# A change to a kernel

A Trainium2 kernel in raw Bass. Each change is traced through the code before it is run; then its result is given, and at the end why.

## The inputs

From the reference program:

~~~python
kernel_name = 'mk_macaron_d1_jaxref_r4_5ff95c'
~~~

The reference program's inputs, by name, type and shape:

~~~text
L0_attn_x: float32 [4, 2048, 256]
L0_attn_W_q: float32 [256, 256]
L0_attn_W_k: float32 [256, 256]
L0_attn_W_v: float32 [256, 256]
L0_attn_W_g: float32 [256, 256]
L0_attn_W_o: float32 [256, 256]
L0_attn_log_decay: float32 [256]
L0_ffn_norm_g: float32 [256]
L0_ffn_norm_b: float32 [256]
L0_ffn_slot_g: float32 [256]
L0_ffn_slot_b: float32 [256]
L0_ffn_scale: float32 [1]
L0_ffn_slot_embeds: float32 [16, 64, 256]
L0_ffn_Wg: float32 [16, 256, 512]
L0_ffn_bg: float32 [16, 512]
L0_ffn_Wu: float32 [16, 256, 512]
L0_ffn_bu: float32 [16, 512]
L0_ffn_Wd: float32 [16, 512, 256]
L0_ffn_bd: float32 [16, 256]
~~~

## The kernel

This version passes the check below. Parts that the changes do not touch are left out, as marked.

~~~python
import math
from collections import namedtuple
from contextlib import ExitStack
import concourse.bass as bass
from concourse import mybir
F32 = mybir.dt.float32
F32R = mybir.dt.float32r
ALU = mybir.AluOpType
ACT = mybir.ActivationFunctionType
AX_X = mybir.AxisListType.X
P = 128
B, T, D = 4, 2048, 256
E, S, F = 16, 64, 512
CHUNK = 32
EPS = 1e-5
KD = D // P
KF = F // P
SL = E * S
NSC = SL // P
GT = 4
GN = GT * P
NG = T // GN
BANK = 512
HB = SL // BANK
DMA = 16
AT_SLOTS = 34624
AT_ROW_MAX = AT_SLOTS + 4 * KD * SL * B
AT_LOGITS = AT_ROW_MAX + 4 * B * NG * GT
AT_EXP = AT_LOGITS + 4 * NG * NSC * GN
AT_PARTS = AT_EXP + 4 * NSC * GN + 28672
AT_SMALL = AT_PARTS + 32768
LOGITS_GROUP = 4 * NSC * GN
class Scope:
# ... lines 34 to 36 left out
    def sb(self, name, shape, dt=F32):
        return self.ctx.enter_context(self.nc.sbuf_tensor(self.tag + name, shape, dt))
    def ps(self, name, shape):
        return self.ctx.enter_context(self.nc.psum_tensor(self.tag + name, shape, F32))
    def sem(self, name):
        self.named[name] = self.nc.alloc_semaphore(self.tag + name)
        self.sems.append(self.named[name])
        return self.named[name]
# ... lines 45 to 48 left out
class Stage:
    def __init__(self, al, tag):
        self.al, self.tag, self.named = al, tag, {}
    def sb(self, name, shape, offset, dt=F32):
        return self.al.nc.alloc_sbuf_tensor_at(self.al.tag + self.tag + name, shape, dt, offset=offset)
    def row(self, offset, *tensors):
        made = []
        for name, shape, dt in tensors:
            made.append(self.sb(name, shape, offset, dt))
            offset += -(-4 * math.prod(shape[1:]) // 32) * 32
        return made
    def sem(self, name):
        self.named[name] = self.al.sem(self.tag + name)
        return self.named[name]
# ... lines 63 to 69 left out
def pool_wait(pool, c, sem, value, col=0):
    pool.wait_ge(sem, value)
    pool.tensor_tensor(c["pool_carrier"][:, col:col + 1], c["minus_half"][:, 0:1], c["minus_half"][:, 0:1], ALU.add)
def token_places(al, tag):
    st = Stage(al, tag)
    place = AT_EXP + 4 * NSC * GN
    xin = st.row(place, *((f"xin{i}", [P, GT, D], F32) for i in range(2)))
    xT_hi = st.row(place + 12288, *((f"xT_hi{i}", [P, KD, GN], F32R) for i in range(2)))
    xT_lo = st.row(place + 20480, *((f"xT_lo{i}", [P, KD, GN], F32R) for i in range(2)))
    stats0, stats1, mv0, mv1, var_eps0, var_eps1, rstd0, rstd1 = st.row(
# ... lines 80 to 82 left out
def first_tokens(al, c, tag, tk, x_in, banks):
    x_g = x_in.rearrange("b (g p t) d -> (b g) p t d", g=NG, t=GT)
    loaded = [al.sem(f"{tag}loaded{i}") for i in range(2)]
    stats_done, mv_done, var_done, rstd_done, xn_done, tr_done, hi_done, lo_done = (
        al.sem(tag + n) for n in ("stats_done", "mv_done", "var_done", "rstd_done", "xn_done", "tr_done", "hi_done", "lo_done"))
    def load(sp, i):
        sp.dma_start(tk.xin[i][:, :, :], x_g[i]).then_inc(loaded[i], DMA)
    def all_loaded(sp):
        for s in loaded:
            sp.wait_ge(s, DMA)
    def statistics(dve):
        dve.wait_ge(loaded[0], DMA)
        for t in range(GT):
            dve.bn_stats(tk.stats[0][:, t, :], tk.xin[0][:, t, :]).then_inc(stats_done, 1)
        dve_wait(dve, c, stats_done, GT)
        for t in range(GT):
            dve.bn_aggr(tk.mv[0][:, t, :], tk.stats[0][:, t, :]).then_inc(mv_done, 1)
    def scale(pool):
        pool_wait(pool, c, mv_done, GT)
        pool.tensor_scalar(tk.var_eps[0][:, :], tk.mv[0][:, :, 1], 1.0 + EPS, EPS * EPS, ALU.mult, ALU.add).then_inc(var_done, 1)
        pool.wait_ge(var_done, 1)
        pool.tensor_tensor(tk.rstd[0][:, :], tk.var_eps[0][:, :], c["minus_half"][:, 0:GT], ALU.pow).then_inc(rstd_done, 1)
    def normalize(dve):
        dve.wait_ge(rstd_done, 1)
        dve.wait_ge(mv_done, GT)
        for t in range(GT):
            dve.tensor_scalar(tk.xin[0][:, t, :], tk.xin[0][:, t, :], tk.mv[0][:, t, 0:1], tk.rstd[0][:, t:t + 1],
                              ALU.subtract, ALU.mult).then_inc(xn_done, 1)
    def transpose(pe):
        pe.wait_ge(xn_done, GT)
        for k in range(KD):
            for t in range(GT):
                mm = pe.transpose(banks[k][:, t * P:(t + 1) * P], tk.xin[0][:, t, k * P:(k + 1) * P], c["ident"][:, :])
            mm.then_inc(tr_done, 1)
    def hi(act):
        for k in range(KD):
            act.wait_ge(tr_done, k + 1)
            act.activation(tk.xT_hi[0][:, k, :], banks[k][:, :], ACT.Copy).then_inc(hi_done, 1)
    def lo(dve, k):
# ... lines 122 to 128 stand in the diff
        columns, both = al.sb("columns", [P, 2, KD]), al.sb("both", [P, 2, KD])
        gains, offsets, scaled_gain = al.sb("gains", [P, KD]), al.sb("offsets", [P, KD]), al.sb("scaled_gain", [P, KD])
        shift_all = al.sb("shift_all", [P, 1])
        plain, weights = al.sb("plain", [P, KD, SL]), al.sb("weights", [P, KD, SL])
        bias_rows = al.sb("bias_rows", [E * KF, 2, P])
        stats, mv = al.sb("stats", [P, NSC, 6]), al.sb("mv", [P, NSC, 2])
        var_eps, rstd = al.sb("var_eps", [P, NSC]), al.sb("rstd", [P, NSC])
        banks = [al.ps(f"bank{i}", [P, BANK]) for i in range(8)]
        tr, tokens_tr, small = banks[0:KD * HB], banks[KD * HB:KD * HB + KD], banks[KD * HB + KD]
        ps_shift = banks[KD * HB + KD + 1]
# ... lines 139 to 141 left out
        stats_done, mv_done, var_done, rstd_done = (al.sem(n) for n in ("stats_done", "mv_done", "var_done", "rstd_done"))
        emb_done, shift_mm, all_out, shift_done = (al.sem(n) for n in ("emb_done", "shift_mm", "all_out", "shift_done"))
# ... lines 144 to 149 stand in the diff
        block = ctx.enter_context(nc.Block())
        def half_of(n):
            h, k = units[n]
            return k, slice(h * BANK, (h + 1) * BANK)
        @block.sync
        def _(sp):
# ... lines 156 to 161 stand in the diff
                             (c["shift"][:, :], "norm_b")):
                sp.dma_start(place.unsqueeze(2), prm[v].rearrange("(k p a) -> p k a", p=P, a=1),
                             allow_slow_non_contiguous=True).then_inc(columns_loaded, DMA)
# ... lines 165 to 171 stand in the diff
            pool.memset(c["ones"][:, :], 1.0).then_inc(const_done, 1)
            pool.memset(c["minus_half"][:, :], -0.5).then_inc(const_done, 1)
            pool.memset(c["ident"][:, :], 0.0).then_inc(ident_zero, 1)
# ... lines 175 to 180 stand in the diff
            pool.wait_ge(const_done, 3)
            pool.tensor_tensor(rstd[:, :], var_eps[:, :], c["minus_half"][:, 0:NSC], ALU.pow).then_inc(rstd_done, 1)
            tokens.scale(pool)
            pool.wait_ge(columns_loaded, 5 * DMA)
            pool.tensor_scalar(scaled_gain[:, :], c["gain"][:, :], scale[:, 0:1], 0.0, ALU.mult, ALU.add).then_inc(gain_step, 1)
            pool.wait_ge(gain_step, 1)
            pool.tensor_tensor(gains[:, :], scaled_gain[:, :], columns[:, 0, :], ALU.mult).then_inc(gain_step, 1)
# ... lines 188 to 193 stand in the diff
                k, half = half_of(n)
                dve.wait_ge(plain_done, n + 1)
                dve.tensor_scalar(weights[:, k, half], plain[:, k, half], gains[:, k:k + 1], offsets[:, k:k + 1],
                                  ALU.mult, ALU.add).then_inc(weights_done, 1)
# ... lines 198 to 202 left out
            for t in range(NSC):
                if t % PER == 0:
                    dve.wait_ge(emb_loaded[t // PER], DMA)
                dve.bn_stats(stats[:, t, :], emb[:, t, :]).then_inc(stats_done, 1)
# ... lines 207 to 213 stand in the diff
                dve.tensor_scalar(emb[:, t, :], emb[:, t, :], mv[:, t, 0:1], rstd[:, t:t + 1],
                                  ALU.subtract, ALU.mult).then_inc(emb_done, 1)
            tokens.normalize(dve)
# ... lines 217 to 224 left out
            dve.tensor_scalar(shift_all[:, :], ps_shift[:, NSC:NSC + 1], 1.0, None, ALU.mult).then_inc(all_out, 1)
            dve.wait_ge(all_out, 1)
            dve.tensor_scalar(c["slot_shift"][:, :], ps_shift[:, 0:NSC], shift_all[:, 0:1], scale[:, 0:1],
                              ALU.add, ALU.mult).then_inc(shift_done, 1)
# ... lines 229 to 234 stand in the diff
                    mm = pe.transpose(tr[n][:, j * P:(j + 1) * P], emb[:, h * (BANK // P) + j, k * P:(k + 1) * P],
                                      c["ident"][:, :])
# ... lines 237 to 244 left out
            for sc in range(NSC + 1):
                if sc % (NSC // HB) == 0 and sc < NSC:
                    pe.wait_ge(plain_done, KD * (sc // (NSC // HB) + 1))
                for k in range(KD):
                    mm = pe.matmul(ps_shift[:, sc:sc + 1], plain[:, k, sc * P:(sc + 1) * P] if sc < NSC else c["ones"][:, :],
                                   both[:, 1 if sc == NSC else 0, k:k + 1], start=k == 0, stop=k == KD - 1)
# ... lines 251 to 256 stand in the diff
                act.activation(plain[:, k, half], tr[n][:, :], ACT.Copy).then_inc(plain_done, 1)
            for n in range(KD * HB):
# ... lines 259 to 264 left out
def route_stage(c, al, tk, banks, experts, x_in, x_stored, slots, neg_row_max, logits_dram, xn_dram, inv_dram):
# ... lines 266 to 268 left out
    xin, xT_hi, xT_lo, stats, mv, var_eps, rstd = tk
# ... lines 270 to 280 left out
    minus_mean, offset = (minus_mean0, minus_mean1), (offset0, offset1)
    xT = al.sb("xT", [P, KD, GN], AT_SMALL + 2048)
# ... lines 283 to 287 left out
    stats_done, mv_done, var_done, rstd_done = (al.sem(n) for n in ("stats_done", "mv_done", "var_done", "rstd_done"))
# ... lines 289 to 451 left out
    def dve_program(dve):
# ... lines 453 to 499 left out
        def normalize(i):
            dve.wait_ge(rstd_done, i + 1)
            dve.wait_ge(mv_done, GT * (i + 1))
            for t in range(GT):
                last = dve.tensor_scalar(xin[i][:, t, :], xin[i][:, t, :], mv[i][:, t, 0:1],
                                         rstd[i][:, t:t + 1], ALU.subtract, ALU.mult)
            last.then_inc(xn_done, 1)
# ... lines 507 to 599 left out
    def act_program(act):
# ... lines 601 to 605 left out
        def normalize(b, g, par, tiles=range(GT)):
            if exists(b, g, 2) and act_normalizes(b, g):
                for t in tiles:
                    if t == 0:
                        act.wait_ge(offset_done, by_act(b, g))
                    last = act.activation(xin[par][:, t, :], xin[par][:, t, :], ACT.Identity, bias=offset[par][:, t:t + 1],
                                          scale=rstd[par][:, t:t + 1])
                if t == GT - 1:
                    last.then_inc(xn_by_act, 1)
        def logits_out(b, g, i, sc, drain):
# ... lines 616 to 619 left out
            act.activation(lt[:, g, sc, :], ps_l[sc % 2][:, :], ACT.Identity,
                           bias=c["slot_shift"][:, sc:sc + 1]).then_inc(logit_out, 1)
# ... lines 622 to 745 left out
        def transpose_exp(j, g, t, fill, halves=range(HB)):
# ... lines 747 to 863 left out
def expert_stage(nc, c, al, banks, route, combine, prm, slots, eout, neg_row_max, max_rows_dram):
# ... lines 865 to 871 left out
    raw = {n: (raw0[i], raw1[i]) for i, n in enumerate("gud")}
# ... lines 873 to 884 left out
        al.sem(n) for n in ("max_hi_done", "max_lo_done", "max_tr", "max_out", "max_stored"))
# ... lines 886 to 899 left out
    def load_weights(sp, e, q):
# ... lines 901 to 987 left out
    def act_program(act):
# ... lines 989 to 995 left out
        def emit(pair, first, last):
            for q in range(2):
# ... lines 998 to 1000 left out
                for f in range(KF):
# ... lines 1002 to 1004 left out
                    act.activation(gel[q][:, f, :], ps_h[f][:, 0:R], ACT.Gelu,
                                   bias=c["biases"][:, bass.ds(e * KF + f, 1)]).then_inc(gelu_done, 1)
# ... lines 1007 to 1109 left out
def combine_stage(nc, c, al, banks, experts, x_in, x_out, logits_dram, max_rows_dram, eout, stored, following):
# ... lines 1111 to 1125 left out
    xin0, xin1, xout0, xout1 = al.row(AT_LOGITS + 2 * LOGITS_GROUP, *((n, [P, GT, D], F32) for n in ("xin0", "xin1", "xout0", "xout1")))
    xin, xout = (xin0, xin1), (xout0, xout1)
    eo = al.sb("eo", [P, 2, NSC, W], AT_SLOTS, F32R)
    max_rows = [al.sb("max_rows0", [P, GN], first_place + 16384, F32R), al.sb("max_rows1", [P, GN], AT_EXP + 16384, F32R)]
    ones = al.sb("ones", [P, P], first_place + 18432, F32R)
# ... lines 1131 to 1135 left out
    last_store_waits = stored is None
    if last_store_waits:
        stored = [al.sem(f"stored{i}") for i in range(2)]
    att = following(banks[5:7]) if following else None
# ... lines 1140 to 1155 left out
    def ahead_of(b):
        return att is not None and isinstance(b, int) and b == B - 1
# ... lines 1158 to 1166 left out
    def make_ones(pool):
        pool.memset(rd(ones[:, :]), 1.0).then_inc(ones_done, 1)
    def shift(dve, n, par, sc):
# ... lines 1170 to 1173 left out
        dve.tensor_tensor(lt[par][:, sc, :], lt[par][:, sc, :], ps_r[par][:, :], ALU.add).then_inc(shifted, 1)
    def first_shifts(dve, begin, end):
        for sc in range(begin, end):
            shift(dve, 0, 0, sc)
    def spread_max(pe, n, par, first):
# ... lines 1179 to 1181 left out
        pe.matmul(ps_r[par][:, :], ones[0:2, :], max_rows[par][0:2, :], start=True, stop=True).then_inc(max_mm, 1)
# ... lines 1183 to 1186 left out
    def sp_program(sp):
        x_g = x_in.rearrange("b (g p t) d -> (b g) p t d", g=NG, t=GT)
        y_g = x_out.rearrange("b (g p t) d -> (b g) p t d", g=NG, t=GT)
        def load_x(n, par):
            sp.dma_start(xin[par][:, :, :], x_g[n]).then_inc(x_loaded[par], DMA)
        def store(n, par):
            sp.wait_ge(finished, GT * (n + 1))
            sp.dma_start(y_g[n], xout[par][:, :, :]).then_inc(stored[par], DMA)
# ... lines 1195 to 1203 left out
        def emit(b):
            for g in range(NG):
                i = b * NG + g
                if known(b, g) >= 1:
# ... lines 1208 to 1215 stand in the diff
                    for h in range(2):
                        sp.wait_ge(lo_by_pool, len(BY_POOL) * i + (h + 1) * len(BY_POOL) // 2)
                        sp.sem_inc(half_read, 1)
# ... lines 1219 to 1224 stand in the diff
                    att.load_weights(sp, "vgo")
                    att.load_tokens(sp, 1)
        batches(sp, emit)
        store(LAST, 1)
        if att is not None:
            att.all_loaded(sp)
        if last_store_waits:
            for s in stored:
                sp.wait_ge(s, B * NG // 2 * DMA)
    def pool_program(pool):
# ... lines 1235 to 1238 left out
        def first_slot_out(sc):
            pool_wait(pool, c, experts["eout_done"], 1 + 2 * B * (sc + 1))
            pool.tensor_scalar(eo[:, 0, sc, 0:D], eout[:, 0, sc, :], 1.0, 0.0, ALU.mult, ALU.add).then_inc(eo_hi_first, 1)
# ... lines 1242 to 1250 left out
        for sc in range(NSC - 1):
            first_slot_out(sc)
        pool.wait_ge(experts["hidden_mm"], KF * (E - 1))
        def emit(b):
            for g in range(NG):
                i = b * NG + g
                for m, sc in enumerate(BY_POOL):
                    lo_part(i, g % 2, sc)
                    if known(b, g) == 0 and m == 1:
                        first_slot_out(NSC - 1)
# ... lines 1261 to 1272 stand in the diff
            dve.wait_ge(hi_done, NSC * n + sc + 1)
            dve.tensor_tensor(e_lo[:, sc, :], ps_e[BY_DVE.index(sc) % 2][:, :], rd(e_hi[:, sc, :]),
                              ALU.subtract).then_inc(lo_by_dve, 1)
        def finish(n, par, t, first):
            dve.wait_ge(mixed, GT * n + t + 1)
            dve.reciprocal(half_inv[t][:, :], ps_y[t][:, D:D + 1]).then_inc(inv_done, 1)
            if t == 0:
                dve.wait_ge(x_loaded[par], DMA * (n // 2 + 1))
                if not first:
                    dve.wait_ge(stored[par], DMA * (n // 2))
            dve.wait_ge(inv_done, GT * n + t + 1)
            dve.scalar_tensor_tensor(out=xout[par][:, t, :], in0=ps_y[t][:, 0:D], scalar=half_inv[t][:, :],
                                     in1=xin[par][:, t, :], op0=ALU.mult, op1=ALU.add).then_inc(finished, 1)
        for sc in range(NSC):
# ... lines 1287 to 1290 left out
        def emit(b):
            for g in range(NG):
                i = b * NG + g
                n = known(b, g)
                for sc in range(NSC):
# ... lines 1296 to 1301 left out
                    if sc >= NSC - 2:
                        for t in range(1) if sc == NSC - 2 else range(1, GT):
                            finish(i, g % 2, t, n < 2)
# ... lines 1305 to 1316 stand in the diff
        batches(dve, emit)
    def act_program(act):
        def slot_out_hi(b, par, sc):
            act.activation(eo[:, par, sc, 0:D], eout[:, b, sc, :], ACT.Copy).then_inc(eo_hi_done, 1)
        def exponential(n, par, sc, first):
            act.wait_ge(shifted, NSC * n + sc + 1)
            if sc in BY_DVE:
# ... lines 1324 to 1328 left out
                act.activation(ps_e[k % 2][:, :], lt[par][:, sc, :], ACT.Exp).then_inc(exp_done, 1)
            else:
                act.activation(lt[par][:, sc, :], lt[par][:, sc, :], ACT.Exp).then_inc(exp_done, 1)
# ... lines 1332 to 1344 left out
        def emit(b):
            for g in range(NG):
                i = b * NG + g
                for sc in range(NSC):
# ... lines 1349 to 1352 left out
                    if exists(b, 0, NG) and sc == TAIL - 1:
                        if g == 0 and known(b, g) > 0:
                            act.wait_ge(mixed, NT * b)
# ... lines 1356 to 1367 stand in the diff
                    for k in range(KD):
                        att.tokens_hi(act, k)
# ... lines 1370 to 1430 left out
def attention_places(al, tag):
    st = Stage(al, tag)
    after_outputs = AT_SLOTS + 2 * 4 * GT * D
    free = AT_EXP + 40960
    xout = st.row(AT_SLOTS, *((f"xout{i}", [P, GT, D], F32) for i in range(2)))
    base0, base1, xT_hi1, xT_lo1, xT1, qT, v, gate0, sc = st.row(
        after_outputs, ("base0", [P, GT, D], F32), ("base1", [P, GT, D], F32), ("xT_hi1", [P, KD, GN], F32R),
        ("xT_lo1", [P, KD, GN], F32R), ("xT1", [P, KD, GN], F32), ("qT", [P, KD, GN], F32), ("v", [P, GT, D], F32),
        ("gate0", [P, KD, GN], F32), ("sc", [P, GT, P], F32))
    raw = st.row(AT_LOGITS, *((f"raw_{n}", [P, KD, D], F32) for n in "qkvgo"))
    xin1, xT_lo0, gate1, o, o_hi, o_lo, xn1 = st.row(
        AT_LOGITS + 10240, ("xin1", [P, GT, D], F32), ("xT_lo0", [P, KD, GN], F32R), ("gate1", [P, KD, GN], F32),
# ... lines 1443 to 1508 stand in the diff
        dve.bn_stats(pl.stats[:, t, :], pl.xin[0][:, t, :]).then_inc(stats_done, 1)
        if t == GT - 1:
            dve_wait(dve, c, stats_done, GT)
            for t in range(GT):
                dve.bn_aggr(pl.mv[0][:, t, :], pl.stats[:, t, :]).then_inc(mv_done, 1)
    def scale(pool):
        pool_wait(pool, c, mv_done, GT)
        pool.tensor_scalar(pl.var_eps[:, :], pl.mv[0][:, :, 1], 1.0, EPS, ALU.mult, ALU.add).then_inc(var_done, 1)
        pool.wait_ge(var_done, 1)
        pool.tensor_tensor(pl.rstd[0][:, :], pl.var_eps[:, :], c["minus_half"][:, 0:GT], ALU.pow).then_inc(rstd_done, 1)
        pool.tensor_scalar(pl.minus_mean[:, :], pl.mv[0][:, :, 0], -1.0, 0.0, ALU.mult, ALU.add).then_inc(minus_done, 1)
        pool.wait_ge(rstd_done, 1)
        pool.wait_ge(minus_done, 1)
        pool.tensor_tensor(pl.offset[:, :], pl.minus_mean[:, :], pl.rstd[0][:, :], ALU.mult).then_inc(offset_done, 1)
    def normalize(act, t):
        if t == 0:
            act.wait_ge(offset_done, 1)
        act.activation(pl.xn[0][:, t, :], pl.xin[0][:, t, :], ACT.Identity, bias=pl.offset[:, t:t + 1],
                       scale=pl.rstd[0][:, t:t + 1]).then_inc(xn_done, 1)
    def weights(pe, n):
        if n == 0:
            pe.wait_ge(w_loaded, 5 * DMA)
        if n >= 2:
            pe.wait_ge(w_lo_done, 2 * (n - 1))
# ... lines 1533 to 1541 left out
        mm.then_inc(w_tr, 1)
    def weights_hi(act, n):
        act.wait_ge(w_tr, n + 1)
        for m in range(2):
            w, k = jobs[2 * n + m]
            act.activation(pl.w_hi[w][:, k, :], banks[n % 2][:, m * D:(m + 1) * D], ACT.Copy).then_inc(w_hi_done, 1)
    def weights_lo(dve, n):
        dve.wait_ge(w_hi_done, 2 * (n + 1))
        for m in range(2):
            w, k = jobs[2 * n + m]
            dve.tensor_tensor(pl.w_lo[w][:, k, :], banks[n % 2][:, m * D:(m + 1) * D], rd(pl.w_hi[w][:, k, :]),
                              ALU.subtract).then_inc(w_lo_done, 1)
    def transpose(pe, k):
        pe.wait_ge(xn_done, GT)
        pe.wait_ge(w_lo_done, 6 + 2 * k)
        for t in range(GT):
            mm = pe.transpose(banks[k][:, t * P:(t + 1) * P], pl.xn[0][:, t, k * P:(k + 1) * P], c["ident"][:, :])
        mm.then_inc(xT_tr, 1)
    def tokens_hi(act, k):
        act.wait_ge(xT_tr, k + 1)
        act.activation(pl.xT[0][:, k, :], banks[k][:, :], ACT.Copy).then_inc(xT_out, 1)
        act.wait_ge(xT_out, k + 1)
        act.activation(pl.xT_hi[0][:, k, :], pl.xT[0][:, k, :], ACT.Copy).then_inc(xT_hi_done, 1)
# ... lines 1565 to 1571 stand in the diff
    with ExitStack() as ctx:
        al = Scope(nc, ctx, tag)
        w_hi, w_lo, mask, xin, xn, base, xout = pl.w_hi, pl.w_lo, pl.mask, pl.xin, pl.xn, pl.base, pl.xout
        xT_hi, xT_lo, xT, qT, v, gate, sc = pl.xT_hi, pl.xT_lo, pl.xT, pl.qT, pl.v, pl.gate, pl.sc
        o, o_hi, o_lo, stats, mv, var_eps, rstd = pl.o, pl.o_hi, pl.o_lo, pl.stats, pl.mv, pl.var_eps, pl.rstd
# ... lines 1577 to 1579 left out
        names = ("stats_done", "mv_done", "var_done", "rstd_done", "xn_done", "base_done", "xT_tr", "xT_hi_done",
# ... lines 1581 to 1596 left out
        def _(sp):
# ... lines 1598 to 1601 left out
            def emit(g, q, before, ahead):
                if ahead == 2:
                    sp.wait_ge(base_done, g + 1)
                    sp.dma_start(xin[q][:, :, :], x_g[g + 2]).then_inc(x_loaded[q], DMA)
# ... lines 1606 to 1609 left out
                if before:
                    sp.wait_ge(y_done, KD * g)
                    sp.dma_start(y_g[g - 1], xout[1 - q][:, :, :]).then_inc(stored[1 - q], DMA)
            groups(sp, emit)
            sp.wait_ge(y_done, KD * NGR)
            sp.dma_start(y_g[NGR - 1], xout[1][:, :, :]).then_inc(stored[1], DMA)
            tokens.all_loaded(sp)
        @block.gpsimd
        def _(pool):
            def norm_scale(g, q):
                pool_wait(pool, c, mv_done, GT * (g + 1))
                pool.tensor_scalar(var_eps[:, :], mv[q][:, :, 1], 1.0, EPS, ALU.mult, ALU.add).then_inc(var_done, 1)
                pool.wait_ge(var_done, g + 1)
                pool.tensor_tensor(rstd[q][:, :], var_eps[:, :], c["minus_half"][:, 0:GT], ALU.pow).then_inc(rstd_done, 1)
            def residual(g, q, first):
# ... lines 1625 to 1627 left out
                pool.tensor_tensor(base[q][:, :, :], xin[q][:, :, :], xn[q][:, :, :], ALU.add).then_inc(base_done, 1)
# ... lines 1629 to 1638 left out
        def _(dve):
            def token_stats(g, q):
                if not (isinstance(g, int) and g == 1):
                    dve.wait_ge(x_loaded[q], DMA * (g // 2))
                for t in range(GT):
                    dve.bn_stats(stats[:, t, :], xin[q][:, t, :]).then_inc(stats_done, 1)
                dve_wait(dve, c, stats_done, GT * (g + 1))
                for t in range(GT):
                    dve.bn_aggr(mv[q][:, t, :], stats[:, t, :]).then_inc(mv_done, 1)
            def normalize(g, q, first):
                dve.wait_ge(rstd_done, g + 1)
                dve.wait_ge(mv_done, GT * (g + 1))
                if not first:
                    dve.wait_ge(xT_tr, KD * (g - 1))
                    dve.wait_ge(base_done, g - 1)
                for t in range(GT):
                    last = dve.tensor_scalar(xn[q][:, t, :], xin[q][:, t, :], mv[q][:, t, 0:1],
                                             rstd[q][:, t:t + 1], ALU.subtract, ALU.mult)
                last.then_inc(xn_done, 1)
# ... lines 1658 to 1742 left out
        def _(pe):
# ... lines 1744 to 1776 left out
            def emit(g, q, before, ahead):
# ... lines 1778 to 1804 left out
                for t in range(GT):
                    cols = slice(t * P, (t + 1) * P)
                    for k in range(KD):
                        mm = pe.matmul(ps_g[0][:, cols], xT[q][:, k, cols], qT[:, k, cols],
# ... lines 1809 to 1813 left out
            pe.wait_ge(o_lo_done, KD * NGR)
            pe.wait_ge(y_done, KD * (NGR - 1))
# ... lines 1816 to 1824 stand in the diff
def feed_forward(nc, c, tag, prm, tk, x_in, x_stored, x_out, stored, scratch, attention=None):
    with ExitStack() as ctx:
        al = Scope(nc, ctx, tag)
        banks = [al.ps(f"bank{i}", [P, BANK]) for i in range(8)]
        route, experts, combine = Stage(al, "r_"), Stage(al, "e_"), Stage(al, "c_")
# ... lines 1830 to 1836 stand in the diff
                                                scratch["max_rows"])
        r_programs = route_stage(c, route, tk, banks, first_expert, x_in, x_stored, slots, neg_row_max, scratch["logits"],
                                 scratch["normalized"], scratch["inverse"])
# ... lines 1840 to 1865 left out
def macaron_kernel(nc, prm, out):
    with ExitStack() as ctx:
        al = Scope(nc, ctx, "")
        c = {n: al.sb(n, [P, w]) for n, w in (("ident", P), ("ones", P), ("minus_half", 8), ("dve_carrier", 1), ("pool_carrier", 2),
                                              ("gain", KD), ("shift", KD), ("slot_shift", NSC),
                                              ("biases", 2 * E * KF))}
        c["emb_hi"], c["emb_lo"] = al.sb("emb_hi", [P, KD, SL], F32R), al.sb("emb_lo", [P, KD, SL], F32R)
# ... lines 1873 to 1885 stand in the diff
_INS = {"x": "L0_attn_x", "W_q": "L0_attn_W_q", "W_k": "L0_attn_W_k", "W_v": "L0_attn_W_v", "W_g": "L0_attn_W_g",
        "W_o": "L0_attn_W_o", "log_decay": "L0_attn_log_decay", "norm_g": "L0_ffn_norm_g", "norm_b": "L0_ffn_norm_b",
        "slot_g": "L0_ffn_slot_g", "slot_b": "L0_ffn_slot_b", "scale": "L0_ffn_scale",
        "slot_embeds": "L0_ffn_slot_embeds", "Wg": "L0_ffn_Wg", "bg": "L0_ffn_bg", "Wu": "L0_ffn_Wu",
        "bu": "L0_ffn_bu", "Wd": "L0_ffn_Wd", "bd": "L0_ffn_bd"}
def kernel(**inputs):
# ... lines 1892 to 1896 left out
    arrays, prm = {}, {}
    for short, name in _INS.items():
        a = _np.ascontiguousarray(inputs[name])
        arrays[f"in_{name}"] = a
        prm[short] = nc.dram_tensor(f"in_{name}", a.shape, _mybir.dt.from_np(a.dtype), kind="ExternalInput").ap()
# ... lines 1902 to 1905 left out
~~~

## The check

Each version is built for the chip and then run in the instruction-level simulator with its race detector on. The run must end, and the outputs must be finite and agree with the reference within bounds. A version can fail by a data race, a semaphore race, a deadlock, NaN or inf, wrong values, a read of memory that it has not written, or a refusal by the build. The simulator fills memory that was never written with NaN and refuses most reads of bytes that still belong to an earlier tile. The race detector takes semaphore waits and drains, with what follows from them, as order. Queue order serves between TensorE's matmuls and transposes, except in the row-tile case below; on another engine it does not order a compute instruction's write after an earlier compute instruction's read, whatever the distance. It also counts as data races, when nothing orders them, two engines on one PSUM bank and 32-partition quadrant, reads included; two matmuls from different row tiles of one tiling mode into one bank and quadrant; and two Pool instructions in which different Q7 cores both read or both write the same 16 partitions, the cores being counted from each operand's start partition. A wait on an engine's compute instruction covers its earlier compute instructions. Most reads of SBUF or PSUM bytes last written under another tensor's name are refused, padding included.

## Change 1, to the kernel above

~~~diff
--- before.py
+++ after.py
@@ -122,7 +122,7 @@
         dve.wait_ge(hi_done, k + 1)
         dve.tensor_tensor(tk.xT_lo[0][:, k, :], banks[k][:, :], rd(tk.xT_hi[0][:, k, :]), ALU.subtract).then_inc(lo_done, 1)
     return FirstTokens(load, all_loaded, statistics, scale, normalize, transpose, hi, lo)
-def setup_stage(nc, c, prm, tk):
+def setup_stage(nc, c, prm, mask_dram, tk):
     with ExitStack() as ctx:
         al = Scope(nc, ctx, "su_")
         emb, scale = al.sb("emb", [P, NSC, D]), al.sb("scale", [P, 1])
@@ -144,6 +144,9 @@
         tr_done, plain_done, weights_done, hi_done, lo_done = (
             al.sem(n) for n in ("tr_done", "plain_done", "weights_done", "hi_done", "lo_done"))
         bias_tr, bias_done = al.sem("bias_tr"), al.sem("bias_done")
+        ld, zcol, steps, mask = (al.sb(n, [P, w]) for n, w in (("ld", 1), ("zcol", 6), ("steps", P), ("mask", P)))
+        ld_loaded, z_step, a_step, steps_done, mask_done, mask_stored = (
+            al.sem(n) for n in ("ld_loaded", "z_step", "a_step", "steps_done", "mask_done", "mask_stored"))
         tokens = first_tokens(al, c, "next_", tk, prm["x"], tokens_tr)
         units = [(h, k) for h in range(HB) for k in range(KD)]
         PER = NSC // 4
@@ -156,6 +159,7 @@
             slots = prm["slot_embeds"].rearrange("e s d -> (e s) d").rearrange("(t p) d -> p t d", p=P)
             for i in range(4):
                 sp.dma_start(emb[:, i * PER:(i + 1) * PER, :], slots[:, i * PER:(i + 1) * PER, :]).then_inc(emb_loaded[i], DMA)
+            sp.dma_start(ld[:, :], prm["log_decay"][0:1].rearrange("(a n) -> a n", a=1).to_broadcast([P, 1])).then_inc(ld_loaded, DMA)
             tokens.load(sp, 0)
             sp.dma_start(scale[:, :], prm["scale"].rearrange("(a n) -> a n", a=1).to_broadcast([P, 1])).then_inc(columns_loaded, DMA)
             for place, v in ((c["gain"][:, :], "norm_g"), (columns[:, 0, :], "slot_g"), (columns[:, 1, :], "slot_b"),
@@ -165,7 +169,10 @@
             for i, name in enumerate(("bg", "bu")):
                 sp.dma_start(bias_rows[:, i, :], prm[name].rearrange("e (c p) -> (e c) p", p=P)).then_inc(bias_loaded, DMA)
             tokens.load(sp, 1)
+            sp.wait_ge(mask_done, 2)
+            sp.dma_start(mask_dram, mask[:, :]).then_inc(mask_stored, DMA)
             tokens.all_loaded(sp)
+            sp.wait_ge(mask_stored, DMA)
             sp.wait_ge(bias_loaded, 2 * DMA)
         @block.gpsimd
         def _(pool):
@@ -175,6 +182,7 @@
             pool.wait_ge(ident_zero, 1)
             pool.affine_select(out=c["ident"][:, :], in_=c["ident"][:, :], compare_op=ALU.not_equal, fill=1.0,
                                base=0, pattern=[[-1, P]], channel_multiplier=1).then_inc(const_done, 1)
+            pool.iota(steps[:, :], [[1, P]], base=0, channel_multiplier=-1, allow_small_or_imprecise_dtypes=True).then_inc(steps_done, 1)
             pool.wait_ge(mv_done, NSC)
             pool.tensor_scalar(var_eps[:, :], mv[:, :, 1], 1.0, EPS, ALU.mult, ALU.add).then_inc(var_done, 1)
             pool.wait_ge(var_done, 1)
@@ -188,6 +196,13 @@
             pool.tensor_tensor(offsets[:, :], scaled_gain[:, :], columns[:, 1, :], ALU.mult).then_inc(gain_step, 1)
             for i in range(2):
                 pool.tensor_tensor(both[:, i, :], columns[:, i, :], c["shift"][:, :], ALU.mult).then_inc(both_done, 1)
+            pool.wait_ge(a_step, 3)
+            blocks = mask[:, :].rearrange("p (c i) -> p c i", i=CHUNK)
+            pool.affine_select(out=mask[:, :], in_=mask[:, :], compare_op=ALU.is_ge, fill=0.0, base=0,
+                               pattern=[[1, P]], channel_multiplier=-1).then_inc(mask_done, 1)
+            pool.wait_ge(mask_done, 1)
+            pool.affine_select(out=blocks, in_=blocks, compare_op=ALU.is_ge, fill=0.0, base=0,
+                               pattern=[[-CHUNK, P // CHUNK], [0, CHUNK]], channel_multiplier=1).then_inc(mask_done, 1)
         @block.vector
         def _(dve):
             def slot_weights(n):
@@ -207,7 +222,18 @@
             for t in range(NSC):
                 dve.wait_ge(stats_done, t + 1)
                 dve.bn_aggr(mv[:, t, :], stats[:, t, :]).then_inc(mv_done, 1)
+            dve.wait_ge(ld_loaded, DMA)
+            dve.tensor_scalar(zcol[:, 0:1], ld[:, :], -1.0, 0.0, ALU.mult, ALU.max).then_inc(z_step, 1)
+            dve.wait_ge(z_step, 1)
+            dve.scalar_tensor_tensor(out=zcol[:, 1:2], in0=zcol[:, 0:1], scalar=2.0, in1=ld[:, :],
+                                     op0=ALU.mult, op1=ALU.add).then_inc(z_step, 1)
+            dve.wait_ge(steps_done, 1)
+            dve.tensor_scalar(steps[:, :], steps[:, :], 0.0, None, ALU.max).then_inc(z_step, 1)
             tokens.statistics(dve)
+            dve.wait_ge(a_step, 2)
+            dve.tensor_tensor(zcol[:, 5:6], zcol[:, 0:1], zcol[:, 3:4], ALU.add).then_inc(z_step, 1)
+            dve.wait_ge(z_step, 4)
+            dve.tensor_scalar(zcol[:, 4:5], zcol[:, 5:6], -1.0, None, ALU.mult).then_inc(z_step, 1)
             dve.wait_ge(rstd_done, 1)
             dve.wait_ge(mv_done, NSC)
             for t in range(NSC):
@@ -229,6 +255,7 @@
         @block.tensor
         def _(pe):
             pe.wait_ge(const_done, 3)
+            pe.wait_ge(steps_done, 1)
             for n, (h, k) in enumerate(units):
                 pe.wait_ge(emb_done, (h + 1) * NSC // HB)
                 for j in range(BANK // P):
@@ -251,6 +278,12 @@
                 mm.then_inc(shift_mm, 1)
         @block.scalar
         def _(act):
+            act.wait_ge(z_step, 2)
+            act.activation(zcol[:, 2:3], zcol[:, 1:2], ACT.Exp, scale=-1.0).then_inc(a_step, 1)
+            act.wait_ge(a_step, 1)
+            act.activation(zcol[:, 3:4], zcol[:, 2:3], ACT.Ln, bias=c["ones"][:, 0:1]).then_inc(a_step, 1)
+            act.wait_ge(z_step, 5)
+            act.activation(mask[:, :], steps[:, :], ACT.Exp, scale=zcol[:, 4:5]).then_inc(a_step, 1)
             for n in range(KD * HB):
                 k, half = half_of(n)
                 act.wait_ge(tr_done, n + 1)
@@ -1208,8 +1241,6 @@
                     store(i - 1, (g + 1) % 2)
                     if exists(b, g, 1):
                         load_x(i + 1, (g + 1) % 2)
-                if ahead_of(b) and g == 0:
-                    att.load_tokens(sp, 0)
                 if exists(b, g, 2):
                     sp.wait_ge(max_mm, i + 1)
                     load_max_rows(sp, i + 2, g % 2)
@@ -1219,6 +1250,7 @@
                         sp.wait_ge(exp_done, NSC * i + (h + 1) * NSC // 2)
                         load_logits(sp, i + 2, g % 2, h)
                 if ahead_of(b) and g == 0:
+                    att.load_tokens(sp, 0)
                     sp.wait_ge(eo_lo_done, NSC * (B - 1))
                     att.load_weights(sp, "qk")
                 if ahead_of(b) and g == 1:
@@ -1261,12 +1293,8 @@
                     if exists(b, 0, NG) and m == 1:
                         for k in range(NSC // NG):
                             slot_out_lo(b + 1, (b + 1) % 2, NSC // NG * g + k)
-                if ahead_of(b) and g == 0:
-                    att.steps(pool)
-                if ahead_of(b) and g == 1:
+                if ahead_of(b) and g == 2:
                     att.scale(pool)
-                if ahead_of(b) and g == NG - 1:
-                    att.mask(pool)
         batches(pool, emit)
     def dve_program(dve):
         def lo_part(n, par, sc):
@@ -1305,12 +1333,8 @@
                             if ahead_of(b) and g == NG - 1 and t < KD:
                                 att.tokens_lo(dve, t)
                     if ahead_of(b):
-                        if g == 1 and sc == 2:
-                            att.decay(dve, 0)
-                        if (g, sc) in ((0, 3), (0, 6), (1, 1), (1, 4)):
-                            att.statistics(dve, 2 * g + (sc > 3))
-                        if g == 2 and sc == 4:
-                            att.decay(dve, 1)
+                        if (g, sc) in ((1, 4), (1, 6), (2, 1), (2, 3)):
+                            att.statistics(dve, 2 * g - 2 + (sc in (3, 6)))
                         if g == NG - 1:
                             for part in {0: (0, 1), 2: (2,), 3: (3,)}.get(sc, ()):
                                 att.weights_lo(dve, part)
@@ -1356,12 +1380,8 @@
                         for k in range(NSC // NG):
                             slot_out_hi(b + 1, (b + 1) % 2, NSC // NG * g + k)
                     if ahead_of(b):
-                        if g == 1 and sc == NSC - 1:
-                            att.decay_log(act)
-                        if g == 2 and sc % 2:
-                            att.normalize(act, sc // 2)
-                        if g == 2 and sc == NSC - 1:
-                            att.decay_powers(act)
+                        if g == NG - 1 and sc < GT:
+                            att.normalize(act, sc)
                         if g == NG - 1 and 3 <= sc < 7:
                             att.weights_hi(act, sc - 3)
                 if ahead_of(b) and g == NG - 1:
@@ -1443,66 +1463,34 @@
         ("o", [P, KD, GN], F32), ("o_hi", [P, KD, GN], F32R), ("o_lo", [P, KD, GN], F32R), ("xn1", [P, GT, D], F32))
     w_hi = st.row(free, *((f"hi_{n}", [P, KD, D], F32R) for n in "mvgo"))
     w_lo = st.row(free + 8192, *((f"lo_{n}", [P, KD, D], F32R) for n in "mvgo"))
-    mask, steps, ld, zcol, xin0, xn0, xT0, xT_hi0, stats, mv0, mv1, var_eps, rstd0, rstd1, minus_mean, offset = st.row(
-        free + 16384, ("mask", [P, P], F32), ("steps", [P, P], F32), ("ld", [P, 1], F32), ("zcol", [P, 6], F32),
-        ("xin0", [P, GT, D], F32), ("xn0", [P, GT, D], F32), ("xT0", [P, KD, GN], F32), ("xT_hi0", [P, KD, GN], F32R),
+    mask, xin0, xn0, xT0, xT_hi0, stats, mv0, mv1, var_eps, rstd0, rstd1, minus_mean, offset = st.row(
+        free + 16384, ("mask", [P, P], F32), ("xin0", [P, GT, D], F32), ("xn0", [P, GT, D], F32), ("xT0", [P, KD, GN], F32), ("xT_hi0", [P, KD, GN], F32R),
         ("stats", [P, GT, 6], F32), ("mv0", [P, GT, 2], F32), ("mv1", [P, GT, 2], F32), ("var_eps", [P, GT], F32),
         ("rstd0", [P, GT], F32), ("rstd1", [P, GT], F32), ("minus_mean", [P, GT], F32), ("offset", [P, GT], F32))
-    return Attention(dict(zip("qkvgo", raw)), dict(zip("mvgo", w_hi)), dict(zip("mvgo", w_lo)), ld, zcol, steps, mask,
+    return Attention(dict(zip("qkvgo", raw)), dict(zip("mvgo", w_hi)), dict(zip("mvgo", w_lo)), mask,
                      (xin0, xin1), (xn0, xn1), (base0, base1), xout, (xT_hi0, xT_hi1), (xT_lo0, xT_lo1), (xT0, xT1), qT, v,
                      (gate0, gate1), sc, o, o_hi, o_lo, stats, (mv0, mv1), var_eps, (rstd0, rstd1), minus_mean, offset)
-def attention_ahead(al, c, prm, x_in, x_stored, pl, banks):
+def attention_ahead(al, c, prm, x_in, x_stored, mask_dram, pl, banks):
     x_g = x_in.rearrange("b (g t p) d -> (b g) p t d", g=NG, t=GT)
-    w_loaded, ld_loaded = al.sem("n_w_loaded"), al.sem("n_ld_loaded")
+    w_loaded, mask_loaded = al.sem("n_w_loaded"), al.sem("n_mask_loaded")
     x_loaded = [al.sem(f"n_x_loaded{i}") for i in range(2)]
-    names = ("w_tr", "w_hi_done", "w_lo_done", "z_step", "a_step", "steps_done", "mask_done", "stats_done", "mv_done",
+    names = ("w_tr", "w_hi_done", "w_lo_done", "stats_done", "mv_done",
              "var_done", "rstd_done", "minus_done", "offset_done", "xn_done", "xT_tr", "xT_out", "xT_hi_done", "xT_lo_done")
-    (w_tr, w_hi_done, w_lo_done, z_step, a_step, steps_done, mask_done, stats_done, mv_done,
+    (w_tr, w_hi_done, w_lo_done, stats_done, mv_done,
      var_done, rstd_done, minus_done, offset_done, xn_done, xT_tr, xT_out, xT_hi_done, xT_lo_done) = (al.sem("n_" + n) for n in names)
     jobs = [(n, k) for n in "mvgo" for k in range(KD)]
-    raw, ld, zcol, steps, mask = pl.raw, pl.ld, pl.zcol, pl.steps, pl.mask
+    raw = pl.raw
     def load_tokens(sp, i):
         sp.wait_ge(x_stored[i], DMA)
         sp.dma_start(pl.xin[i][:, :, :], x_g[i]).then_inc(x_loaded[i], DMA)
         if i == 0:
-            sp.dma_start(ld[:, :], prm["log_decay"][0:1].rearrange("(a n) -> a n", a=1).to_broadcast([P, 1])).then_inc(ld_loaded, DMA)
+            sp.dma_start(pl.mask[:, :], mask_dram).then_inc(mask_loaded, DMA)
     def load_weights(sp, names):
         for n in names:
             sp.dma_start(raw[n][:, :, :], prm["W_" + n].rearrange("(k p) d -> p k d", p=P)).then_inc(w_loaded, DMA)
     def all_loaded(sp):
         sp.wait_ge(x_loaded[1], DMA)
-    def steps_of_tokens(pool):
-        pool.iota(steps[:, :], [[1, P]], base=0, channel_multiplier=-1, allow_small_or_imprecise_dtypes=True).then_inc(steps_done, 1)
-    def decay(dve, part):
-        if part == 0:
-            dve.wait_ge(ld_loaded, DMA)
-            dve.tensor_scalar(zcol[:, 0:1], ld[:, :], -1.0, 0.0, ALU.mult, ALU.max).then_inc(z_step, 1)
-            dve.wait_ge(z_step, 1)
-            dve.scalar_tensor_tensor(out=zcol[:, 1:2], in0=zcol[:, 0:1], scalar=2.0, in1=ld[:, :],
-                                     op0=ALU.mult, op1=ALU.add).then_inc(z_step, 1)
-            dve.wait_ge(steps_done, 1)
-            dve.tensor_scalar(steps[:, :], steps[:, :], 0.0, None, ALU.max).then_inc(z_step, 1)
-        else:
-            dve.wait_ge(a_step, 2)
-            dve.tensor_tensor(zcol[:, 5:6], zcol[:, 0:1], zcol[:, 3:4], ALU.add).then_inc(z_step, 1)
-            dve.wait_ge(z_step, 4)
-            dve.tensor_scalar(zcol[:, 4:5], zcol[:, 5:6], -1.0, None, ALU.mult).then_inc(z_step, 1)
-    def decay_log(act):
-        act.wait_ge(z_step, 2)
-        act.activation(zcol[:, 2:3], zcol[:, 1:2], ACT.Exp, scale=-1.0).then_inc(a_step, 1)
-        act.wait_ge(a_step, 1)
-        act.activation(zcol[:, 3:4], zcol[:, 2:3], ACT.Ln, bias=c["ones"][:, 0:1]).then_inc(a_step, 1)
-    def decay_powers(act):
-        act.wait_ge(z_step, 5)
-        act.activation(mask[:, :], steps[:, :], ACT.Exp, scale=zcol[:, 4:5]).then_inc(a_step, 1)
-    def mask_of_chunks(pool):
-        pool.wait_ge(a_step, 3)
-        blocks = mask[:, :].rearrange("p (c i) -> p c i", i=CHUNK)
-        pool.affine_select(out=mask[:, :], in_=mask[:, :], compare_op=ALU.is_ge, fill=0.0, base=0,
-                           pattern=[[1, P]], channel_multiplier=-1).then_inc(mask_done, 1)
-        pool.wait_ge(mask_done, 1)
-        pool.affine_select(out=blocks, in_=blocks, compare_op=ALU.is_ge, fill=0.0, base=0,
-                           pattern=[[-CHUNK, P // CHUNK], [0, CHUNK]], channel_multiplier=1).then_inc(mask_done, 1)
+        sp.wait_ge(mask_loaded, DMA)
     def statistics(dve, t):
         if t == 0:
             dve.wait_ge(x_loaded[0], DMA)
@@ -1565,7 +1553,7 @@
     def tokens_lo(dve, k):
         dve.wait_ge(xT_hi_done, k + 1)
         dve.tensor_tensor(pl.xT_lo[0][:, k, :], pl.xT[0][:, k, :], rd(pl.xT_hi[0][:, k, :]), ALU.subtract).then_inc(xT_lo_done, 1)
-    return AttentionAhead(load_tokens, load_weights, all_loaded, steps_of_tokens, decay, decay_log, decay_powers, mask_of_chunks, statistics, scale,
+    return AttentionAhead(load_tokens, load_weights, all_loaded, statistics, scale,
                           normalize, weights, weights_hi, weights_lo, transpose, tokens_hi, tokens_lo)
 def attention_stage(nc, c, tag, pl, x_in, x_stored, x_out, stored, tk):
     NGR = B * NG
@@ -1816,9 +1804,9 @@
             rows(ps_t, o_hi, o_lo, "o", y_mm)
 FirstExpert = namedtuple("FirstExpert", "load_first first_gate_up first_up_lo first_down first_in_hi first_in_lo second_gate_up second_gate_lo")
 FirstGroup = namedtuple("FirstGroup", "load_first make_ones first_shifts first_spread")
-Attention = namedtuple("Attention", "raw w_hi w_lo ld zcol steps mask xin xn base xout xT_hi xT_lo xT qT v gate sc o o_hi o_lo "
+Attention = namedtuple("Attention", "raw w_hi w_lo mask xin xn base xout xT_hi xT_lo xT qT v gate sc o o_hi o_lo "
                                     "stats mv var_eps rstd minus_mean offset")
-AttentionAhead = namedtuple("AttentionAhead", "load_tokens load_weights all_loaded steps decay decay_log decay_powers mask statistics scale normalize "
+AttentionAhead = namedtuple("AttentionAhead", "load_tokens load_weights all_loaded statistics scale normalize "
                                               "weights weights_hi weights_lo transpose tokens_hi tokens_lo")
 Tokens = namedtuple("Tokens", "xin xT_hi xT_lo stats mv var_eps rstd")
 FirstTokens = namedtuple("FirstTokens", "load all_loaded statistics scale normalize transpose hi lo")
@@ -1830,7 +1818,7 @@
         slots = route.sb("slots", [P, KD, E, B, S], AT_SLOTS)
         neg_row_max = route.sb("neg_row_max", [P, B, NG, GT], AT_ROW_MAX)
         eout = experts.sb("eout", [P, B, NSC, D], AT_LOGITS)
-        following = (lambda two: attention_ahead(al, c, prm, x_out, stored, attention, two)) if attention else None
+        following = (lambda two: attention_ahead(al, c, prm, x_out, stored, scratch["mask"], attention, two)) if attention else None
         first_group, c_programs = combine_stage(nc, c, combine, banks, experts, x_in, x_out, scratch["logits"],
                                                 scratch["max_rows"], eout, stored, following)
         first_expert, e_programs = expert_stage(nc, c, experts, banks, route, first_group, prm, slots, eout, neg_row_max,
@@ -1873,13 +1861,14 @@
         scratch = {"logits": nc.dram_tensor("logits", (B * NG, P, NSC, GN), F32, kind="Internal").ap(),
                    "max_rows": nc.dram_tensor("max_rows", (2, B * NG, GN), F32, kind="Internal").ap(),
                    "inverse": nc.dram_tensor("inverse", (SL,), F32, kind="Internal").ap(),
+                   "mask": nc.dram_tensor("mask", (P, P), F32, kind="Internal").ap(),
                    "normalized": nc.dram_tensor("normalized", (B * NG, P, GT, D), F32, kind="Internal").ap()}
         x_a = nc.dram_tensor("x_after_ffn", (B, T, D), F32, kind="Internal").ap()
         x_b = nc.dram_tensor("x_after_attention", (B, T, D), F32, kind="Internal").ap()
         first, second = token_places(al, "t1_"), token_places(al, "t2_")
         attention = attention_places(al, "at_")
         a_stored, b_stored = ([al.sem(f"{n}_stored{i}") for i in range(2)] for n in "ab")
-        setup_stage(nc, c, prm, first)
+        setup_stage(nc, c, prm, scratch["mask"], first)
         feed_forward(nc, c, "f1", prm, first, prm["x"], (), x_a, a_stored, scratch, attention)
         attention_stage(nc, c, "at_", attention, x_a, a_stored, x_b, b_stored, second)
         feed_forward(nc, c, "f2", prm, second, x_b, [(s, 1 + B * NG // 2 * DMA) for s in b_stored], out, None, scratch)
~~~

### Trace

1. Inventory, in diff order.
- `setup_stage` gains `mask_dram`.
- It gains SBUF tensors `ld`, `zcol`, `steps`, `mask` and semaphores `ld_loaded`, `z_step`, `a_step`, `steps_done`, `mask_done`, `mask_stored`.
- SP: a load of `ld` after the four `emb` loads; near the end, a store of `mask` to DRAM and a wait on it.
- Pool: `iota` into `steps`; two `affine_select` on `mask` at the end.
- DVE: three small ops before `tokens.statistics`, two after it.
- PE: one more wait, `steps_done`.
- ACT: three activations at the head of its program.
- Combine SP: `att.load_tokens(sp, 0)` moves down within g == 0.
- Combine Pool: `steps` and `mask` calls go; `scale` moves from g 1 to g 2.
- Combine DVE: decay goes; statistics move to (1,4), (1,6), (2,1), (2,3).
- Combine ACT: decay goes; normalize moves to g = 3, sc 0..3.
- `attention_places`: the row loses `steps`, `ld`, `zcol`. The namedtuples shrink. `attention_ahead` loads `mask` from DRAM. `macaron_kernel` adds DRAM `mask`.

2. Space. The setup tensors grow by 512 + 512 + 32 + 32 bytes. The stack holds about 18 KB of constants, then `emb` 8192, `plain` and `weights` 8192 each and smaller ones. The fixed token places start at AT_EXP + 16384 = 149568. The added kilobyte stays far below that.

3. Setup counts. DVE increments `z_step` to 1 (`zcol` 0), 2 (`zcol` 1), 3 (`steps`), 4 (`zcol` 5) and 5 (`zcol` 4). ACT increments `a_step` to 1, 2 and 3. Each has one incrementing engine. ACT's head needs z_step 2, which DVE gives before it waits on anything of ACT. DVE waits a_step 2 after `tokens.statistics`; ACT waits z_step 5; Pool waits a_step 3 after `both`. Pool's earlier waits on other engines are `mv_done`, tokens' `mv_done` (given inside `statistics`, before the DVE wait on a_step) and `columns_loaded`. SP waits mask_done 2 only after all its loads are issued. No cycle appears.

4. Data of `zcol` and `steps`. `zcol[:, 0:1]` is read by the second DVE op after `wait_ge(z_step, 1)`. `zcol[:, 1:2]` is read by ACT after z_step 2. `zcol[:, 2:3]` is read by Ln after a_step 1. `zcol[:, 3:4]` is read by DVE after a_step 2, and `zcol[:, 5:6]` after z_step 4. `steps` is written by Pool, clamped by DVE after steps_done 1, and read by ACT after z_step 5. `mask` is written by ACT, then Pool after a_step 3, then the second select after mask_done 1, then SP after mask_done 2. These columns are all ordered and initialised.

5. The remaining operand of the new ACT code is `bias=c["ones"][:, 0:1]` in the Ln activation. Who writes it, and does ACT follow that write? The writer is Pool at the head of the same block: `pool.memset(c["ones"][:, :], 1.0).then_inc(const_done, 1)`. ACT's program starts with `act.wait_ge(z_step, 2)`, then Exp, then `act.wait_ge(a_step, 1)`, then Ln. Neither is a wait on `const_done`.

6. Could the order come through DVE? z_step 2 is incremented by the `scalar_tensor_tensor`. Before it DVE has waited on `emb_loaded`, `stats_done`, `ld_loaded` and z_step 1. The first and third come from SP's DMAs, and SP issues these without waiting on Pool: its printed body begins with `slots = ...` and the loads. `stats_done` is DVE's own. The first DVE wait on Pool in the printed code is `dve.wait_ge(steps_done, 1)`, which stands after the z_step 2 increment and before z_step 3. ACT passes its wait at 2, so it does not inherit that edge. The next ACT wait that would inherit it is z_step 5, after the Ln.

7. Lines 198 to 202 of the old file are left out of the DVE program. They follow `slot_weights` and are five lines, the size of one more helper such as the low-part function that `lo_done` needs. A `const_done` wait there would close the gap, but none is printed. Before the change this Ln ran in the combine stage, long after setup's block, so the missing wait was harmless there.

8. The new `pe.wait_ge(steps_done, 1)` orders PE only; ACT gets nothing from PE before its first `tr_done` wait, which comes after the Ln. In practice the memset probably ends long before the `emb` and `ld` DMAs land (about 2 us fixed cost each, by the Trainium skill's DMA page), so the value would be right. The check, however, counts only semaphore waits and drains, with what follows from them, as order between these two instructions. In 00-overview the Trainium skill says that engines run in parallel and synchronise only through semaphores. The Pool write and ACT read of `ones` are therefore unordered.

9. DRAM `mask`. SP waits `mask_stored` before the setup block ends, and the load in combine is in a later block. In `attention_ahead`, `mask_loaded` is waited in `all_loaded`, before the attention block reads `mask`. That closes.

10. Place of `mask` at free + 16384 = AT_EXP + 57344. The DMA into it follows `sp.wait_ge(x_stored[0], DMA)`, as `xin0` beside it does. `xin0` slides down by 576 bytes to the bytes of the old `steps`, `ld` and `zcol`. The row now ends lower, still under AT_SMALL. The other users of this region are largely in omitted lines, so nothing further is settled.

11. Statistics indices. (1,4) gives 2 - 2 + 0 = 0; (1,6) gives 1; (2,1) gives 4 - 2 + 0 = 2; (2,3) gives 3. All four t occur once, in order, and `bn_aggr` follows at 3. Pool's scale at the end of g 2 waits mv_done 4 from DVE at (2,3). ACT normalizes t = 0..3 at g = 3, sc 0..3, after offset_done. PE's transposes need xn_done 4 and w_lo_done 6, then 8, and `weights_hi` parts 0..3 come at sc 3..6, after or beside normalize. No part needs a later one in the printed order.

12. SP in combine: `load_tokens(sp, 0)` now follows waits on `max_mm` and `exp_done` of group 0 of the last batch. Their producers need nothing of `att` at g 0, since statistics begin at (1,4). No hang arises.

13. Weighing. One fault stands out: Ln's read of `c["ones"]` by ACT against Pool's memset, with no semaphore path between them in the printed lines. It lies in the first stage, so it would be met before anything in combine. It depends on ordering, not on values, and the detector should report it whatever the timing. The only reserve is the five unseen DVE lines. The forecast is a data race.

Verdict before the run: it fails with a data race (chance of passing: 12 in 100).

### Result

The version failed with a data race.

~~~text
RaceCondition: Single-core race (core 0)
READ(ones) without proper synchronization with prior op WRITE(ones) which is Pool instruction #5, but this READ is only synchronized with Pool instructions through #4.
Prior Instruction I-146 :  PL Memset out=[dt.float32@ones_set:[[128, 128], [1, 128]]] mode=Const constant=1065353216  update:S[su_const_done]++1
Current Instruction I-329 : ACT Activation wait:S[su_a_step]>=1 out=[dt.float32@su_zcol_set+3:[[6, 128], [1, 1]]] in=[dt.float32@su_zcol_set+2:[[6, 128], [1, 1]], dt.float32@ones_set:[[128, 128], [1, 1]], 1, 0] func=ActivationFunctionType.Ln  update:S[su_a_step]++1
~~~

## Trying a fix

Steps 5 to 8 found this fault. The prior write of `ones` is I-146, Pool instruction #5, which increments `su_const_done`; the current read is ACT's I-329, the Ln waiting for `su_a_step` 1, synchronised with Pool only through #4. ACT needs its own wait on `const_done`.

~~~diff
--- before.py
+++ after.py
@@ -279,4 +279,5 @@
         @block.scalar
         def _(act):
+            act.wait_ge(const_done, 3)
             act.wait_ge(z_step, 2)
             act.activation(zcol[:, 2:3], zcol[:, 1:2], ACT.Exp, scale=-1.0).then_inc(a_step, 1)
~~~

ACT now waits for all three `const_done` increments, so the memset of `ones` is ordered before the Ln, as it is for PE. Pool gives them after waiting only on its own `ident_zero` in the printed lines, so no cycle arises. No count or space total changes. The remaining risk is a second fault in the combine stage, where loads moved and `xin0` slid down by 576 bytes; the traced orders there hold in print, so passing is likely. Chance of passing: 85 in 100.

The patched version passed the check.

The run confirms that the wait on `const_done` closes the race and that the moved combine code passes in the simulator; the patched version was not run on a chip. The patch cures the fault and keeps the whole change. It asks a little more order than the Ln needs: the memset gives the first of the three increments, and the Exp, which does not read `ones`, now waits for all three too.

## Why change 1 failed

By the check's rule, only semaphore waits and drains, with what follows from them, order Pool's write before ACT's read. DVE's increment of `z_step` to 2 carries no order from that memset, because it stands before DVE's wait on `steps_done`. In the passing kernel the same Ln ran in the later combine stage, after setup's block.

The Trainium skill's overview says that engines synchronise only through semaphores, so the chip does not order the pair either. The memset stands early and the Ln waits behind DMAs with about 2 µs of fixed cost, so a wrong value there looks unlikely; not run.

The trace in hindsight. Steps 5 and 6 decided it, and they hold. The first result settles the doubt of step 7: no wait in the left-out DVE lines ordered the memset before the Ln. Step 11's "No part needs a later one in the printed order" is false as worded: `att.weights_lo` for parts 0 and 1 at sc 0 waits for `att.weights_hi` at sc 3 and 4. That this does not hang rests on left-out lines, since where DVE gives `shifted` for those columns is not printed; so the fix's "the traced orders there hold in print" also went too far. Step 10 left the region's other users open. The patched version keeps both arrangements, so the simulator accepts them.

To carry over. When an instruction moves from a later stage into the block that initialises its constants, list every operand, the bias included, and follow a semaphore path from each constant's writer to the engine that now reads it. A wait on a third engine's increment counts only if that engine, before the increment, had passed a wait that leads back, directly or through further engines, to the writing instruction or to a later compute instruction or drain of the writer's engine.
